# A change to a kernel

A Trainium2 kernel in raw Bass. Each change is traced through the code before it is run; then its result is given, and at the end why.

## The inputs

The reference program's inputs, by name, type and shape:

~~~text
x: float32 [12500, 256]
src: int32 [200000]
dst: int32 [200000]
L0_gnn_W: float32 [256, 256]
L0_gnn_att_src: float32 [4, 64]
L0_gnn_att_dst: float32 [4, 64]
L0_gnn_bias: float32 [256]
L0_gnn_ln_gamma: float32 [256]
L0_gnn_ln_beta: float32 [256]
L0_mix_w_norm1: float32 [256]
L0_mix_w_qkv: float32 [256, 768]
L0_mix_w_out: float32 [256, 256]
L0_mix_b_out: float32 [256]
L0_mix_w_norm2: float32 [256]
L0_ffn_gamma: float32 [256]
L0_ffn_beta: float32 [256]
L0_ffn_Wr: float32 [256, 8]
L0_ffn_br: float32 [8]
L0_ffn_W1: float32 [8, 256, 512]
L0_ffn_b1: float32 [8, 512]
L0_ffn_W2: float32 [8, 512, 256]
L0_ffn_b2: float32 [8, 256]
~~~

## The kernel

This version passes the check below. Parts that the changes do not touch are left out, as marked.

~~~python
import math
from contextlib import ExitStack, contextmanager
import concourse.bass as bass
from concourse import mybir
P = 128
N = 12500
D = 256
E = 200000
TILES = (N + P - 1) // P
TAIL = N - (TILES - 1) * P
NP = TILES * P
GH = 4
# ... lines 13 to 16 left out
SUM = D + GH
ROW = D + 2 * GH
WIDE = D + 4 * GH
G = 4
SPAN = G * P
SUPERS = -(-E // SPAN)
RING = 6
TURN = RING * G
TURNS = -(-SUPERS // RING)
COLS = TURNS * TURN
WINDOWS = TILES
PAIRS = SUPERS + WINDOWS - 1
PAIR_RING = 8
PAIR_HEAD = PAIR_RING
MSGS = 4
# ... lines 32 to 37 stand in the diff
assert all(x * INVERSE >> INVERSE_BITS == x // RING for x in range(SUPERS))
assert PAIRS % PAIR_RING == 0 and PAIRS <= 512 and SUPERS <= 512
EPART = 125
ECOL = E // EPART
NO_NODE = (1 << 15) - 1
CHUNK = 7
CHUNKS = TILES // CHUNK
X_RING = 4
R_RING = 4
assert CHUNKS * CHUNK == TILES and CHUNKS % 2 == 0
SPREAD = 50.0
FAR = 1e30
EXPERTS = 8
HID = 512
HC = HID // P
# ... lines 53 to 58 left out
ROW_RING = 3
# ... lines 60 to 70 left out
RMAX = bass.bass_isa.ReduceOp.max
class Store:
    pass
def allocate(nc, ctx):
    def sb(name, shape, dt=F32):
        return ctx.enter_context(nc.sbuf_tensor(name, shape, dt))
# ... lines 77 to 86 left out
    s.turned = nc.dram_tensor("turned", [CHUNKS * P, CHUNK * D], F32).ap()
# ... lines 88 to 100 left out
    s.ident = sb("ident", [P, P])
# ... lines 102 to 109 left out
    before = nc.snapshot_sems()
# ... lines 111 to 128 left out
def from_item(eng, sem, n, first, value):
    if not isinstance(n, int) or n >= first:
        eng.wait_ge(sem, value)
def fixed(eng, value):
    return value if isinstance(value, int) else eng.snap(value)
# ... lines 134 to 148 left out
def project(nc, s, x, src_table, dst_row, dst, W, att_src, att_dst, gat_bias, w_norm1, w_qkv):
    with ExitStack() as ctx:
        def sb(name, shape, dt=F32):
            return ctx.enter_context(nc.sbuf_tensor(name, shape, dt))
        def psum(name, shape):
            return ctx.enter_context(nc.psum_tensor(name, shape, F32))
        def sem(name):
            return nc.alloc_semaphore(name=name)
# ... lines 157 to 215 left out
        with nc.Block() as block:
            @block.sync
            def _(sp):
                def load(c):
                    full = min((c + 1) * CHUNK, TILES - 1) - c * CHUNK
                    if c >= X_RING:
                        sp.wait_ge(r_ready, (c - X_RING + 1) * CHUNK)
                        sp.wait_ge(stats_done, (c - X_RING + 1) * CHUNK)
                    sp.dma_start(x_in[:, c % X_RING, 0:full, :],
                                 x[c * CHUNK * P:(c * CHUNK + full) * P, :].rearrange("(t p) d -> p t d", p=P)).then_inc(x_loaded[c % X_RING], 16)
                def store(c):
                    sp.wait_ge(rT_ready, (c + 1) * CHUNK)
                    sp.dma_start(s.turned[c * P:(c + 1) * P, :], rT[:, c % 2, :, :].rearrange("p t d -> p (t d)")).then_inc(turned_stored[c % 2], 16)
# ... lines 229 to 232 left out
                load(0)
# ... lines 234 to 237 left out
                for c in range(1, X_RING):
                    load(c)
# ... lines 240 to 249 left out
                for c in range(CHUNKS):
                    if c + X_RING < CHUNKS:
                        load(c + X_RING)
# ... lines 253 to 257 left out
            def _(g):
                g.memset(s.ident[:, :], 0.0).then_inc(ident_set, 1)
                g.wait_ge(ident_set, 1)
                g.affine_select(out=s.ident[:, :], in_=s.ident[:, :], compare_op=ALU.not_equal, fill=1.0,
# ... lines 262 to 280 left out
                while step:
# ... lines 282 to 286 left out
                    g.indirect_dma_start(found[:, :], None, dst_rows,
                                         bass.IndirectOffsetOnAxis(ap=probe[:, :], axis=0)).then_inc(probed, 16)
# ... lines 289 to 403 left out
            def _(act):
# ... lines 405 to 410 left out
                def copy_rT(t):
# ... lines 412 to 416 left out
                    act.activation(rT[:, c % 2, t % CHUNK, :], ps_t[:, t % 2, 0:D], ACT.Copy).then_inc(rT_ready, 1)
                def columns(t):
                    act.wait_ge(h_ready, t + 1)
                    act.activation(s.sums[:, t, D:ROW], ps_h[:, t % 2, D:ROW], ACT.Copy, scale=h_scale[:, t:t + 1]).then_inc(cols_ready, 1)
                    act.activation(s.scores[:, t, :].rearrange("p (a h) -> p a h", a=2),
                                   ps_h[:, t % 2, D:WIDE].rearrange("p (a b) -> p a b", a=2)[:, :, 0:GH],
                                   ACT.Copy, scale=h_scale[:, t:t + 1]).then_inc(cols_ready, 1)
# ... lines 424 to 443 left out
            def _(pe):
                pe.wait_ge(ident_set, 2)
                def transpose_r(t):
# ... lines 447 to 449 left out
                    for c in range(C):
                        mm = pe.transpose(ps_t[:, t % 2, c * P:(c + 1) * P], r[:, t % R_RING, c * P:(c + 1) * P], s.ident[:, :])
                    mm.then_inc(rT_psum, 1)
                def project_h(t):
# ... lines 454 to 459 left out
                    for c in range(C):
                        mm = pe.matmul(ps_h[:, t % 2, 0:WIDE], rT[:, t // CHUNK % 2, t % CHUNK, c * P:(c + 1) * P], w_ext[:, c, :],
                                       start=(c == 0), stop=(c == C - 1))
                    mm.then_inc(h_psum, 1)
                in_turn([transpose_r, project_h], [0, 2], TILES)
def check_inputs(nc, s, plan):
    with ExitStack() as ctx:
        def sb(name, shape, dt=F32):
            return ctx.enter_context(nc.sbuf_tensor(name, shape, dt))
# ... lines 469 to 494 left out
def faulty(eng, s, k):
    return eng.value_load(s.fault[0:1, k:k + 1], min_val=0, max_val=1)
def sort_by_window(nc, s, dst_table):
    with ExitStack() as ctx:
        def sb(name, shape, dt=F32):
            return ctx.enter_context(nc.sbuf_tensor(name, shape, dt))
        def sem(name):
            return nc.alloc_semaphore(name=name)
# ... lines 503 to 505 left out
        window = sb("j_window", [P, COLS])
        before = sb("j_before", [P, P])
        hot = sb("j_hot", [P, P])
# ... lines 509 to 522 left out
        ps_rank = ctx.enter_context(nc.psum_tensor("j_ps_rank", [P, 512], F32))
        ps_count = ctx.enter_context(nc.psum_tensor("j_ps_count", [P, 512], F32))
# ... lines 525 to 527 left out
        hot_ready = sem("j_hot_ready")
# ... lines 529 to 533 left out
        with nc.Block() as block:
# ... lines 535 to 540 left out
            def _(g):
                with g.If(faulty(g, s, 0) != 0):
# ... lines 543 to 546 left out
                    with g.Fori(0, COLS // 2) as i:
                        for u in range(2):
                            g.wait_ge(placed, i * 2 + (u + 1))
                            g.sem_inc(s.wait_seen, 1)
                            g.indirect_dma_start(s.src_placed, bass.IndirectOffsetOnAxis(ap=entry_i[:, :], axis=0),
                                                 src_now[:, :], None).then_inc(scattered[u], 16)
                            g.indirect_dma_start(s.dst_placed, bass.IndirectOffsetOnAxis(ap=pos_i[:, :], axis=0),
# ... lines 554 to 560 left out
            def _(pe):
                with pe.If(faulty(pe, s, 0) != 0):
                    with pe.Fori(0, COLS) as c:
                        pe.wait_ge(hot_ready, c + 1)
                        pe.matmul(ps_count[:, 0:P], s.ones[:, :], hot[:, :], start=True, stop=True).then_inc(counted, 1)
                    pe.wait_ge(masked, 2)
                    with pe.Fori(0, COLS) as c:
                        pe.wait_ge(hot_ready, c + (COLS + 1))
                        pe.matmul(ps_count[:, 0:P], s.ones[:, :], hot[:, :], start=True, stop=True)
                        pe.matmul(ps_rank[:, 0:P], before[:, :], hot[:, :], start=True, stop=True).then_inc(counted, 1)
            @block.vector
            def _(v):
                with v.If(faulty(v, s, 0) != 0):
# ... lines 574 to 578 left out
                    v.tensor_scalar(window[:, :], window_i[:, :], float(P - 1), None, ALU.min).then_inc(step, 1)
                    v.wait_ge(step, 4)
                    def one_hot(c):
                        v.tensor_scalar(hot[:, :], s.row_iota[:, :], window[:, bass.ds(c, 1)], None, ALU.is_equal).then_inc(hot_ready, 1)
# ... lines 583 to 591 left out
                    v.tensor_tensor(own[:, :], start[:, 1:P + 1], s.ident[:, :], ALU.mult).then_inc(step, 1)
# ... lines 593 to 597 left out
                    def place_chunk(c, u, turn, n):
                        one_hot(c)
                        from_item(v, scattered[1 - u], c, 1, turn * 32 + 32 * u)
                        v.tensor_copy(src_now[:, :], every_src[:, bass.ds(c, 1)]).then_inc(placed_parts, 1)
                        v.tensor_copy(dst_now[:, :], every_dst[:, bass.ds(c, 1)]).then_inc(placed_parts, 1)
# ... lines 603 to 605 left out
                        v.tensor_tensor(own[:, :], place[:, :], hot[:, :], ALU.mult).then_inc(step, 1)
# ... lines 607 to 627 left out
def plan_pairs(nc, s, plan):
    with ExitStack() as ctx:
        def sb(name, shape, dt=F32):
            return ctx.enter_context(nc.sbuf_tensor(name, shape, dt))
        def sem(name):
            return nc.alloc_semaphore(name=name)
# ... lines 634 to 637 left out
        after = sb("after", [P, PAIRS])
# ... lines 639 to 642 left out
        ps_window = ctx.enter_context(nc.psum_tensor("plan_ps_window", [P, 512], F32))
        ps_crossed = ctx.enter_context(nc.psum_tensor("plan_ps_crossed", [P, 512], F32))
# ... lines 645 to 651 left out
        with nc.Block() as block:
            @block.sync
            def _(sp):
# ... lines 655 to 661 left out
                sp.dma_start(plan.entry[:, :], s.entry_dram.rearrange("(p c) -> p c", c=PAIR_RING * ENTRY)).then_inc(packed, 16)
                sp.dma_start(plan.window[:, :], s.window_dram.rearrange("(p c) -> p c", c=PAIR_RING)).then_inc(packed, 16)
                sp.dma_start(plan.pairs_before[:, :], s.before_dram.rearrange("(p c) -> p c", c=PAIR_RING)).then_inc(packed, 16)
                sp.wait_ge(packed, 48)
            @block.gpsimd
            def _(g):
                g.wait_ge(plan.index_in[0], 16)
                for q in range(EARLY):
                    for k in range(G):
                        g.indirect_dma_start(plan.rows[:, q, k, :], None, s.node_rows,
                                             bass.IndirectOffsetOnAxis(ap=plan.index[:, 0, q * G + k:q * G + k + 1], axis=0)).then_inc(plan.rows_in[q], 16)
            @block.tensor
            def _(pe):
                pe.wait_ge(masks, 2)
                pe.matmul(ps_window[:, 0:PAIRS], s.ones[0:WINDOWS, :], after[0:WINDOWS, :], start=True, stop=True)
                pe.matmul(ps_crossed[:, 0:SUPERS + 1], s.ones[0:WINDOWS, :], crossed[0:WINDOWS, :], start=True, stop=True).then_inc(counted, 1)
# ... lines 678 to 710 left out
def shift_by_target(nc, s, plan):
    with ExitStack() as ctx:
        def sb(name, shape, dt=F32):
            return ctx.enter_context(nc.sbuf_tensor(name, shape, dt))
        def sem(name):
            return nc.alloc_semaphore(name=name)
        index = sb("l_index", [P, G], I32)
        targets = sb("l_targets", [P, SPAN], I16)
        rows = sb("l_rows", [P, G, ROW])
        away = sb("l_away", [P, G, P])
        wide = sb("l_wide", [P, G, GH, P])
        reach = sb("l_reach", [P, G, GH, P])
        best = sb("l_best", [P, GH, G])
        best_of = sb("l_best_of", [P, GH])
        peaks = sb("l_peaks", [P, TILES, GH])
        ps_wide = ctx.enter_context(nc.psum_tensor("l_ps_wide", [P, G, 512], F32))
# ... lines 727 to 730 left out
        turned = sem("l_turned")
        folded = sem("l_folded")
        STEPS = 3 + 2 * G
        with nc.Block() as block:
            @block.sync
            def _(sp):
                with sp.If(faulty(sp, s, 1) != 0):
                    table = s.src_table.rearrange("(p c) o -> p (c o)", p=P)
                    with sp.Fori(0, PAIRS) as n:
                        past = sp.value_load(plan.entry_row[0:1, bass.ds(n, 1), 2], min_val=1, max_val=SUPERS)
                        sp.wait_ge(folded, n + 1)
                        sp.dma_start(index[:, :], table[:, bass.ds(past * G - G, G)]).then_inc(edges_in, 16)
                        sp.dma_start(targets[:, :], s.dst_row[bass.ds(past * SPAN - SPAN, SPAN), :].rearrange("n o -> (n o)").partition_broadcast(P))\
                          .then_inc(edges_in, 16)
            @block.gpsimd
            def _(g):
                with g.If(faulty(g, s, 1) != 0):
                    with g.Fori(0, PAIRS) as n:
                        g.wait_ge(edges_in, n * 32 + 32)
                        g.sem_inc(s.wait_seen, 1)
                        for k in range(G):
                            g.indirect_dma_start(rows[:, k, :], None, s.node_rows,
                                                 bass.IndirectOffsetOnAxis(ap=index[:, k:k + 1], axis=0)).then_inc(rows_in, 16)
            @block.tensor
            def _(pe):
                with pe.If(faulty(pe, s, 1) != 0):
                    with pe.Fori(0, PAIRS) as n:
                        pe.wait_ge(wide_ready, n + 1)
                        for k in range(G):
                            for h in range(GH):
                                mm = pe.matmul(ps_wide[:, k, h * P:(h + 1) * P], wide[:, k, h, :], s.ident[:, :], start=True, stop=True)
                        mm.then_inc(turned, 1)
            @block.vector
            def _(v):
                with v.If(faulty(v, s, 1) != 0):
                    v.tensor_copy(peaks[:, :, :], s.scores[:, :, 0:GH]).then_inc(folded, 1)
                    with v.Fori(0, PAIRS) as n:
                        w = v.value_load(plan.window_row[0:1, bass.ds(n, 1)], min_val=0, max_val=WINDOWS - 1)
# ... lines 769 to 771 left out
                        v.tensor_scalar(away[:, :, :], targets[:, :].rearrange("p (g n) -> p g n", g=G), plan.node_id[:, bass.ds(n, 1)], -1.0,
                                        ALU.is_equal, ALU.add).then_inc(step, 1)
                        v.wait_ge(rows_in, n * (16 * G) + 16 * G)
                        v.tensor_copy(wide[:, :, :, :],
                                      rows[:, :, D:D + GH].unsqueeze(3).to_broadcast([P, G, GH, P])).then_inc(wide_ready, 1)
                        v.wait_ge(step, m + 1)
                        v.tensor_scalar(away[:, :, :], away[:, :, :], FAR, None, ALU.mult).then_inc(step, 1)
                        v.wait_ge(turned, n + 1)
                        v.wait_ge(step, m + 2)
                        for k in range(G):
                            v.tensor_tensor(reach[:, k, :, :], ps_wide[:, k, :].rearrange("p (h n) -> p h n", h=GH),
                                            away[:, k, :].unsqueeze(1).to_broadcast([P, GH, P]), ALU.add).then_inc(step, 1)
                        v.wait_ge(step, m + (2 + G))
                        for k in range(G):
                            v.tensor_reduce(best[:, :, k:k + 1], reach[:, k, :, :], AX.X, ALU.max).then_inc(step, 1)
                        v.wait_ge(step, m + (2 + 2 * G))
                        v.tensor_reduce(best_of[:, :], best[:, :, :], AX.X, ALU.max).then_inc(step, 1)
                        v.wait_ge(step, m + (3 + 2 * G))
                        mine = peaks[:, bass.ds(w, 1), :].rearrange("p t h -> p (t h)")
# ... lines 791 to 806 left out
    return at
KV_AT = {KV_FIRST + 7 * t // 3: t for t in range(TILES)}
MIX_AT = paced()
assert len(MIX_AT) == TILES
assert len(MIX_AT) == TILES
def attend_edges(nc, s, plan, x, w_out, b_out, out):
    with ExitStack() as ctx:
        def sb(name, shape, dt=F32):
            return ctx.enter_context(nc.sbuf_tensor(name, shape, dt))
        def sem(name):
# ... lines 817 to 823 stand in the diff
        hot = sb("hot", [P, MSGS, SPAN])
        e1 = sb("e1", [P, 2, G, 2 * GH])
        e2 = sb("e2", [P, 2, G, 2 * GH])
        e3 = sb("e3", [P, 2, G, GH])
        e4 = sb("e4", [P, 2, G, GH])
        msg = sb("msg", [P, MSGS, G, SUM])
        blank = sb("c_blank", [P, 1, XW])
        area = sb("area", [P, 10 * D])
        values = sb("values", [P, 2, C, P + 1])
        wo = sb("wo", [P, C, D])
        bout = sb("bout", [1, D])
        bout_parts = sb("bout_parts", [1, PARTS, D], BF16)
        ones_h = sb("ones_h", [1, P], BF16)
        z = sb("z", [P, 2, MH])
        rT = area[:, 0:2 * D].rearrange("p (u n) -> p u n", u=2)
        exps = area[:, 2 * D:4 * D]
        keys = area[:, 4 * D:6 * D].rearrange("p (u n) -> p u n", u=2)
        q_out = area[:, 6 * D:8 * D].rearrange("p (u n) -> p u n", u=2)
        q_in = area[:, 0:2 * D].rearrange("p (u n) -> p u n", u=2)
        x_row = area[:, 2 * D:4 * D].rearrange("p (u n) -> p u n", u=2)
        xn = area[:, 4 * D:6 * D].rearrange("p (u n) -> p u n", u=2)
        hh = area[:, 6 * D:8 * D].rearrange("p (u n) -> p u n", u=2)
        heads = area[:, 8 * D:9 * D]
# ... lines 847 to 854 stand in the diff
        ps_q = ctx.enter_context(nc.psum_tensor("ps_q", [P, 512], F32))
        ps_acc = ctx.enter_context(nc.psum_tensor("ps_acc", [P, 512], F32))
        acc = ps_acc[:, 0:C * (P + 1)].rearrange("p (c n) -> p c n", c=C)
        att = ps_acc[:, 0:C * (P + 4)].rearrange("p (c n) -> p c n", c=C)
        ps_turn = ps_q[:, 0:D]
        ps_out = ps_kv[:, 0:D]
        blank_set = sem("c_blank_set")
        blank_stored = sem("c_blank_stored")
        index_in = plan.index_in
        targets_in = [sem(f"c_targets_in{j}") for j in range(RING)]
        rows_in = plan.rows_in
        arrived = sem("c_arrived")
        slot_free = sem("c_slot_free")
# ... lines 868 to 876 stand in the diff
        e_bounded = sem("c_e_bounded")
        w_ready = sem("c_w_ready")
        den_ready = sem("c_den_ready")
        msg_ready = sem("c_msg_ready")
        sum_psum = sem("c_sum_psum")
        sum_added = sem("c_sum_added")
        self_step = sem("c_self_step")
        self_exp = sem("c_self_exp")
        self_set = sem("c_self_set")
# ... lines 886 to 915 left out
        def in_pairs(steps, lag, at=()):
            for n in range(PAIRS + max(lag)):
                for k, step in enumerate(steps):
                    if 0 <= n - lag[k] < PAIRS:
                        step(n - lag[k], (n - lag[k]) % PAIR_RING)
                for table, late, step in at:
                    if n - late in table:
                        step(table[n - late])
        with nc.Block() as block:
            @block.sync
            def _(sp):
                table = s.src_table.rearrange("(p c) o -> p (c o)", p=P)
                def fetch_targets(q):
                    j = q % RING
                    sp.dma_start(targets[:, j, :], s.dst_row[q * SPAN:(q + 1) * SPAN, :].rearrange("n o -> (n o)").partition_broadcast(P))\
# ... lines 931 to 933 left out
                def track(q):
                    j = q % RING
                    turn = q // RING
                    sp.wait_ge(rows_in[j], turn * (16 * G) + 16 * G)
# ... lines 938 to 942 left out
                    weighed = sp.value_load(plan.pairs_before[before // PAIR_RING:before // PAIR_RING + 1, before % PAIR_RING:before % PAIR_RING + 1],
                                            min_val=1, max_val=PAIRS)
# ... lines 945 to 958 left out
            def _(g):
# ... lines 960 to 963 left out
                def gather(q, m, two_turns):
# ... lines 965 to 972 left out
                    for k in range(G):
                        g.indirect_dma_start(rows[:, j, k, :], None, s.node_rows,
                                             bass.IndirectOffsetOnAxis(ap=index[:, b, j * G + k:j * G + k + 1], axis=0)).then_inc(rows_in[j], 16)
                for m in range(EARLY, UNROLL):
                    gather(m, m, 0)
                with g.Fori(1, LOOPS) as i:
                    for m in range(UNROLL):
                        gather(i * UNROLL + m, m, i)
                for q in range(LOOPS * UNROLL, SUPERS):
# ... lines 982 to 988 stand in the diff
                v.wait_ge(table_step, 2)
# ... lines 990 to 996 stand in the diff
                v.wait_ge(self_step, 1)
                v.scalar_tensor_tensor(self_t[:, :, :], self_w[:, :, :], 0.2, self_w[:, :, :], ALU.mult, ALU.max).then_inc(self_step, 1)
                v.wait_ge(self_step, 2)
                v.tensor_tensor(self_w[:, :, :], self_t[:, :, :], s.shift[:, :, GH:2 * GH], ALU.subtract).then_inc(self_step, 1)
                v.wait_ge(self_step, 3)
                v.tensor_scalar(self_t[:, :, :], self_w[:, :, :], 0.0, None, ALU.min).then_inc(self_step, 1)
                v.memset(values[:, :, :, :], 1.0).then_inc(ones_set, 1)
                v.wait_ge(self_exp, 1)
                v.tensor_copy(s.sums[:, :, D:SUM], self_w[:, :, :]).then_inc(self_set, 1)
                windows = [v.alloc_register(f"window{k}") for k in range(PAIR_RING)]
                slots = [v.alloc_register(f"slot{k}") for k in range(4)]
                arrivals = [v.alloc_register(f"arrival{k}") for k in range(2)]
                unused = v.alloc_register("unused")
                needed = v.alloc_register("needed")
                def slot(j):
                    return v.snap(slots[j % 4], min_val=0, max_val=RING - 1)
                def look_up(n, j):
                    v.load([slots[j % 4], windows[j], arrivals[j % 2], unused],
                           plan.entry[n // PAIR_RING:n // PAIR_RING + 1, 4 * j:4 * j + 4])
                def one_hot(n, j):
# ... lines 1017 to 1029 stand in the diff
                    v.wait_ge(tgt_folded, n + 1)
                    v.tensor_tensor(e2[:, j % 2, :, :], rows[:, bass.ds(here, 1), :, D:ROW].rearrange("p j g k -> p (j g) k"),
                                    e1[:, j % 2, :, :], ALU.add).then_inc(scored, 1)
                def leaky(n, j):
                    v.wait_ge(scored, n + 1)
                    v.tensor_tensor(e3[:, j % 2, :, :], e2[:, j % 2, :, 0:GH], e2[:, j % 2, :, GH:2 * GH], ALU.max).then_inc(e_ready, 1)
                def weigh(n, j):
                    here = slot(j)
                    v.wait_ge(w_ready, n + 1)
                    m = msg[:, j % MSGS, :, :]
                    v.tensor_tensor(m[:, :, 0:D].rearrange("p g (h f) -> p g h f", h=GH),
                                    rows[:, bass.ds(here, 1), :, 0:D].rearrange("p j g (h f) -> p (j g) h f", h=GH),
                                    ps_w[:, 0:G * GH].rearrange("p (g h) -> p g h", g=G).unsqueeze(3).to_broadcast([P, G, GH, GF]), ALU.mult).then_inc(msg_ready, 1)
# ... lines 1043 to 1046 left out
                def add_sum(n, j):
                    w = v.snap(windows[j], min_val=0, max_val=WINDOWS - 1)
                    v.wait_ge(self_set, 1 + min(n + 1, TILES))
                    v.wait_ge(sum_psum, n + 1)
                    from_item(v, sum_added, n, 1, n)
                    dest = s.sums[:, bass.ds(w, 1), 0:SUM].rearrange("p t d -> p (t d)")
# ... lines 1053 to 1061 left out
                def keep_kv(t):
# ... lines 1063 to 1068 left out
                    for q in range(PARTS):
                        v.tensor_copy(bout_parts[:, q, :], bout[:, :]).then_inc(bias_split, 1)
                        if q + 1 < PARTS:
# ... lines 1072 to 1094 left out
                    v.wait_ge(out_psum, t + 1)
                    if t >= 2:
                        v.wait_ge(mixed_stored[u], 16 * (t // 2))
                    v.tensor_tensor(hh[:, u, :], ps_out, xn[:, u, :], ALU.add).then_inc(hh_ready, 1)
                def measure(t):
                    v.wait_ge(hh_ready, t + 1)
                    v.bn_stats(s.mix_stats[:, t, :], hh[:, t % 2, :]).then_inc(s.mix_stat, 1)
                in_pairs([own_row, one_hot, fold, add_sum, score, leaky, weigh, look_up], [0, 1, 2, 6, 2, 2, 3, 0],
                         [(KV_AT, 3, elu), (KV_AT, 6, keep_kv), (MIX_AT, 2, divide), (MIX_AT, 5, add_xn), (MIX_AT, 5, measure)])
# ... lines 1104 to 1112 stand in the diff
                def weights(n, j):
                    act.wait_ge(e_bounded, n + 1)
                    from_item(act, sum_psum, n, MSGS, n - (MSGS - 1))
                    act.activation(msg[:, j % MSGS, :, D:SUM], e4[:, j % 2, :, :], ACT.Exp, scale=-1.0).then_inc(den_ready, 1)
                    from_item(act, msg_ready, n, 1, n)
                    act.activation(ps_w[:, 0:G * GH].rearrange("p (g h) -> p g h", g=G), e4[:, j % 2, :, :], ACT.Exp, scale=-1.0).then_inc(w_ready, 1)
                def load_rT(t):
                    c, i = t // CHUNK, t % CHUNK
                    if t >= 2:
                        act.wait_ge(kv_psum, t - 1)
                    act.dma_start(rT[:, t % 2, :], s.turned[c * P:(c + 1) * P, i * D:(i + 1) * D]).then_inc(rT_in[t % 2], 16)
                def exponents(t):
# ... lines 1125 to 1133 left out
                    act.activation(values[:, u, :, 0:P], ps_kv[:, D:2 * D].rearrange("p (c n) -> p c n", c=C), ACT.Copy).then_inc(v_ready, 1)
                    if t == TILES - 1:
                        act.activation(values[:, u, :, P:P + 1], s.valid[:, t:t + 1].unsqueeze(2).to_broadcast([P, C, 1]), ACT.Copy).then_inc(v_ready, 1)
# ... lines 1137 to 1162 left out
                    act.dma_start(s.residual[t * P:(t + 1) * P, :], xn[:, t % 2, :]).then_inc(xn_stored[t % 2], 16)
                def copy_headsT(t):
                    act.wait_ge(headsT_psum, t + 1)
                    if t >= 1:
                        act.wait_ge(out_psum, t)
                    act.activation(headsT, ps_turn, ACT.Copy).then_inc(headsT_ready, 1)
                def store_hh(t):
                    act.wait_ge(hh_ready, t + 1)
                    act.dma_start(s.mixed[t * P:(t + 1) * P, :], hh[:, t % 2, :]).then_inc(mixed_stored[t % 2], 16)
# ... lines 1172 to 1178 stand in the diff
                          (MIX_AT, -3, load_mix), (MIX_AT, 0, normalise), (MIX_AT, 2, store_xn), (MIX_AT, 3, copy_headsT),
                          (MIX_AT, 6, store_hh)])
                act.wait_ge(blank_stored, 16)
                for u in range(2):
                    act.wait_ge(xn_stored[u], 16 * (TILES // 2))
# ... lines 1184 to 1207 stand in the diff
                    pe.wait_ge(hot_ready, n + 1)
                    from_item(pe, sum_added, n, 2, n - 1)
                    for k in range(G):
                        mm = pe.matmul(ps_sum[:, j % 2, 0:SUM], hot[:, j % MSGS, k * P:(k + 1) * P], msg[:, j % MSGS, k, :],
                                       start=(k == 0), stop=(k == G - 1))
                    mm.then_inc(sum_psum, 1)
                def kv_and_q(t):
                    u = t % 2
                    pe.wait_ge(rT_in[u], 16 * (t // 2 + 1))
# ... lines 1217 to 1222 left out
                    for m in range(C):
                        for c in range(C):
                            mm = pe.matmul(ps_q[:, m * P:(m + 1) * P], s.wq[:, c, m * P:(m + 1) * P], rT[:, u, c * P:(c + 1) * P],
                                           start=(c == 0), stop=(c == C - 1))
                    mm.then_inc(kv_psum, 1)
                def accumulate(t):
# ... lines 1229 to 1231 left out
                    for m in range(C):
                        mm = pe.matmul(acc[:, m, :], keys[:, u, m * P:(m + 1) * P], values[:, u, m, :],
                                       start=False, stop=(t == TILES - 1), skip_group_check=True)
                    mm.then_inc(acc_done, 1)
                def attend(t):
# ... lines 1237 to 1240 left out
                    for c in range(C):
                        mm = pe.matmul(ps_acc[:, c * (P + 4):(c + 1) * (P + 4)], q_in[:, u, c * P:(c + 1) * P], s.kv[:, c, :],
                                       start=True, stop=True)
                    mm.then_inc(attended, 1)
                def turn_heads(t):
# ... lines 1246 to 1248 left out
                    for c in range(C):
                        mm = pe.transpose(ps_turn[:, c * P:(c + 1) * P], heads[:, c * P:(c + 1) * P], s.ident[:, :])
                    mm.then_inc(headsT_psum, 1)
                def project_out(t):
                    u = t % 2
                    if t == 0:
                        pe.wait_ge(weights_in, 32)
                        pe.wait_ge(bias_split, 1 + PARTS)
                    if t >= 1:
                        pe.wait_ge(hh_ready, t)
                    for q in range(PARTS):
                        pe.matmul(ps_out, ones_h[:, :], bout_parts[:, q, :], start=(q == 0), stop=False)
                    pe.wait_ge(headsT_ready, t + 1)
                    for c in range(C):
                        mm = pe.matmul(ps_out, headsT[:, c * P:(c + 1) * P], wo[:, c, :], start=False, stop=(c == C - 1))
                    mm.then_inc(out_psum, 1)
# ... lines 1265 to 1271 stand in the diff
    with ExitStack() as ctx:
        def sb(name, shape, dt=F32):
            return ctx.enter_context(nc.sbuf_tensor(name, shape, dt))
        def psum(name, shape):
            return ctx.enter_context(nc.psum_tensor(name, shape, F32))
        def sem(name):
            return nc.alloc_semaphore(name=name)
        GE = [P, CHUNK, EXPERTS]
        xn = sb("f_xn", [P, 2, CHUNK, D])
# ... lines 1281 to 1329 left out
        earlier = sb("f_earlier", [P, P])
# ... lines 1331 to 1390 left out
        with nc.Block() as block:
            @block.sync
            def _(sp):
                def load(c):
                    u = c % 2
                    full = min((c + 1) * CHUNK, TILES - 1) - c * CHUNK
                    if c >= 2:
                        sp.wait_ge(summed, c - 1)
                        sp.wait_ge(joined, c - 1)
                    for table, into in ((s.residual, xn), (s.mixed, hh)):
                        sp.dma_start(into[:, u, :, :], table[c * CHUNK * P:(c + 1) * CHUNK * P, :].rearrange("(t p) d -> p t d", p=P))\
                          .then_inc(loaded[u], 16)
                    sp.dma_start(x_row[:, u, 0:full, :], x[c * CHUNK * P:(c * CHUNK + full) * P, :].rearrange("(t p) d -> p t d", p=P))\
                      .then_inc(loaded[u], 16)
                    if c == CHUNKS - 1:
                        sp.dma_start(x_row[0:TAIL, u, CHUNK - 1, :], x[N - TAIL:N, :]).then_inc(last_loaded, 16)
# ... lines 1407 to 1411 left out
                load(0)
# ... lines 1413 to 1421 left out
                load(1)
                sp.wait_ge(blank_set, 2)
                sp.dma_start(s.expert_in[EXPERTS * CAP:EXPERTS * CAP + P, :], blank[:, :]).then_inc(blank_stored, 16)
                for c in range(CHUNKS):
                    store(c)
                    if c + 2 < CHUNKS:
                        load(c + 2)
# ... lines 1429 to 1437 left out
                for e in range(EXPERTS):
                    row = sp.value_load(end_row[0:1, e:e + 1], min_val=0, max_val=EXPERTS * CAP - P)
                    sp.dma_start(s.expert_in[bass.ds(row, P), :], blank[:, :]).then_inc(tails_stored, 16)
# ... lines 1441 to 1444 left out
            def _(g):
# ... lines 1446 to 1461 left out
                for c in range(CHUNKS):
# ... lines 1463 to 1472 left out
                    for i in range(CHUNK):
                        count = TAIL if c * CHUNK + i == TILES - 1 else P
                        for k in range(2):
                            g.indirect_dma_start(s.expert_in, bass.IndirectOffsetOnAxis(ap=slot[0:count, j, k, i:i + 1], axis=0),
# ... lines 1477 to 1480 left out
            def _(act):
# ... lines 1482 to 1504 left out
                def make_rows(c):
# ... lines 1506 to 1510 left out
                    for i in range(CHUNK + 1):
# ... lines 1512 to 1515 left out
                        if i >= 1:
                            act.wait_ge(rowsT_psum, t)
                            act.activation(rowsT[:, (t - 1) % 2, :, :], ps_t[:, (t - 1) % 2, 0:D].rearrange("p (c n) -> p c n", c=C), ACT.Copy).then_inc(rowsT_ready, 1)
# ... lines 1519 to 1522 left out
            def _(pe):
# ... lines 1524 to 1530 left out
                def turn_rows(c):
                    if c >= 2:
                        pe.wait_ge(logit_read, c - 1)
                    for i in range(CHUNK + 1):
                        t = c * CHUNK + i
                        if i < CHUNK:
# ... lines 1537 to 1539 left out
                            for k in range(C):
                                mm = pe.transpose(ps_t[:, t % 2, k * P:(k + 1) * P], rows[:, c % ROW_RING, i, k * P:(k + 1) * P], s.ident[:, :])
                            mm.then_inc(rowsT_psum, 1)
                        if i >= 1:
                            pe.wait_ge(rowsT_ready, t)
                            for k in range(C):
                                mm = pe.matmul(ps_l[:, c % 2, (i - 1) * EXPERTS:i * EXPERTS], rowsT[:, (t - 1) % 2, k, :], wr[:, k, :],
                                               start=(k == 0), stop=(k == C - 1))
                    mm.then_inc(logit_psum, 1)
                pe.wait_ge(router_set, C)
                for c in range(C):
                    mm = pe.matmul(ps_fold[:, 0:EXPERTS], beta_wide[:, c, :], wr[:, c, :], start=(c == 0), stop=(c == C - 1))
                mm.then_inc(router_psum, 1)
                pe.wait_ge(consts, 8)
                pe.wait_ge(router_set, 2 * C)
                def fold_bias(c):
# ... lines 1556 to 1560 left out
                    for e in range(k * EXPERTS // 2, (k + 1) * EXPERTS // 2):
                        for h in range(HC):
                            for m in range(C):
                                mm = pe.matmul(ps_fold[:, e * HC + h:e * HC + h + 1], s.w1[:, e, m * HID + h * P:m * HID + (h + 1) * P], beta_col[:, m:m + 1],
                                               start=(m == 0), stop=(m == C - 1))
                    mm.then_inc(fold_psum, 1)
# ... lines 1567 to 1792 left out
def flat(table, t, *cols):
    part = table[(slice(None), bass.ds(t, 1)) + cols]
    return part.rearrange("p t d -> p (t d)") if len(part.shape) == 3 else part
def run_experts(nc, s, b2, out):
    with ExitStack() as ctx:
        def sb(name, shape, dt=F32):
            return ctx.enter_context(nc.sbuf_tensor(name, shape, dt))
        def psum(name):
            return ctx.enter_context(nc.psum_tensor(name, [P, 2, 512], F32))
        def sem(name):
            return nc.alloc_semaphore(name=name)
# ... lines 1804 to 1832 left out
        def expert_registers(eng, name):
            experts = [eng.alloc_register(f"{name}_expert{k}") for k in range(EX_RING)]
            def look_up(n, j, turn):
                if j % 4 == 0:
                    eng.load(experts[j:j + 4], s.expert_of[0:1, bass.ds(n, 4)])
            def expert(j):
                return eng.snap(experts[j], min_val=0, max_val=EXPERTS - 1)
            return look_up, expert
        with nc.Block() as block:
            @block.sync
            def _(sp):
                sp.dma_start(b2_b.rearrange("p e d -> p (e d)"), b2.rearrange("e d -> (e d)").partition_broadcast(P)).then_inc(b2_in, 16)
                sp.sem_inc(adds_done, 1)
                def load(n, j, turn):
                    row = sp.value_load(s.tile_row[0:1, bass.ds(n, 1)], min_val=0, max_val=EXPERTS * CAP)
                    if not isinstance(n, int) or n >= EX_RING:
                        sp.wait_ge(added[j], turn * 16)
                        sp.sem_inc(adds_done, 1)
                    sp.dma_start(rows[:, j, :], s.expert_in[bass.ds(row, P), :]).then_inc(loaded[j], 16)
                in_tiles(sp, [load], [0])
# ... lines 1853 to 1856 left out
            def _(g):
                def add_rows(n, j, turn):
                    before = g.value_load(s.adds_before[0:1, bass.ds(n, 1)], min_val=1, max_val=EX_TILES)
# ... lines 1860 to 1862 left out
                    g.indirect_dma_start(out, bass.IndirectOffsetOnAxis(ap=rows[:, j, D:D + 1].bitcast(I32), axis=0),
# ... lines 1864 to 1868 left out
            def _(pe):
                look_up, expert = expert_registers(pe, "pe")
                pe.wait_ge(s.experts_in, EXPERT_LOADS)
                def turn_rows(n, j, turn):
                    pe.wait_ge(loaded[j], turn * 16 + 16)
                    from_item(pe, rowsT_ready, n, 2, n - 1)
                    for c in range(C):
                        mm = pe.transpose(ps_t[:, j % 2, c * P:(c + 1) * P], rows[:, j, c * P:(c + 1) * P], s.ident[:, :])
                    mm.then_inc(rowsT_psum, 1)
                def up(n, j, turn):
                    pe.wait_ge(w1_ready, n + 1)
                    pe.wait_ge(rowsT_ready, n + 1)
                    from_item(pe, act_ready, n, 2, n - 1)
                    for k in range(HC):
                        for c in range(C):
                            a = c * HID + k * P
                            mm = pe.matmul(ps_hT[:, j % 2, k * P:(k + 1) * P], w1_now[:, j % 2, a:a + P], rowsT[:, j % 2, c, :],
                                           start=(c == 0), stop=(c == C - 1))
                    mm.then_inc(hT_psum, 1)
                def down(n, j, turn):
                    e = expert(j)
                    pe.wait_ge(act_ready, n + 1)
                    from_item(pe, out_ready, n, 2, n - 1)
                    for c in range(HC):
                        mm = pe.matmul(ps_out[:, j % 2, 0:D], actT[:, j % 2, c, :],
                                       s.w2[:, bass.ds(e, 1), c * D:(c + 1) * D].rearrange("p e n -> p (e n)"),
                                       start=(c == 0), stop=(c == HC - 1))
                    mm.then_inc(out_psum, 1)
                in_tiles(pe, [look_up, turn_rows, down, up], [0, 0, 3, 1])
            @block.scalar
            def _(act):
                look_up, expert = expert_registers(act, "act")
                act.wait_ge(s.experts_in, EXPERT_LOADS)
                def gelu(n, j, turn):
                    e = expert(j)
                    act.wait_ge(hT_psum, n + 1)
                    for c in range(HC):
                        ins = act.activation(actT[:, j % 2, c, :], ps_hT[:, j % 2, c * P:(c + 1) * P], ACT.Gelu,
                                             bias=s.b1T[:, bass.ds(e * HC + c, 1)])
# ... lines 1908 to 1910 left out
            def _(v):
# ... lines 1912 to 1917 left out
                def place_w1(n, j, turn):
                    e = expert(j)
                    from_item(v, hT_psum, n, 2, n - 1)
                    v.tensor_copy(w1_now[:, j % 2, :], s.w1[:, bass.ds(e, 1), :].rearrange("p e n -> p (e n)")).then_inc(w1_ready, 1)
                def gate(n, j, turn):
                    v.wait_ge(loaded[j], turn * 16 + 16)
                    v.tensor_scalar(part[:, j:j + 1], rows[:, j, D + 1:D + 2], s.expert_f[:, bass.ds(n, 1)], rows[:, j, D + 2:D + 3],
# ... lines 1925 to 1942 left out
def program(nc, x, src_table, dst_row, dst_table, dst, W, att_src, att_dst, gat_bias, ln_gamma, ln_beta, w_norm1, w_qkv, w_out, b_out, w_norm2,
            gamma, beta, Wr, br, W1, b1, W2, b2, out):
    with ExitStack() as ctx:
        def sb(name, shape, dt=F32):
            return ctx.enter_context(nc.sbuf_tensor(name, shape, dt))
        s = allocate(nc, ctx)
        s.fault = sb("fault", [P, 2], I32)
        s.mix_stats = sb("mix_stats", [P, TILES, 6])
        s.mix_stat = ctx.enter_context(nc.semaphore("mix_stat"))
        s.wait_seen = ctx.enter_context(nc.semaphore("wait_seen"))
        with stage(nc):
            project(nc, s, x, src_table, dst_row, dst, W, att_src, att_dst, gat_bias, w_norm1, w_qkv)
        with stage(nc), ExitStack() as plan_ctx:
            plan = Plan()
            plan.node_id = plan_ctx.enter_context(nc.sbuf_tensor("pair_node_id", [P, PAIRS], F32))
            plan.entry = plan_ctx.enter_context(nc.sbuf_tensor("pair_entry", [PAIRS // PAIR_RING, PAIR_RING * ENTRY], I32))
            plan.window = plan_ctx.enter_context(nc.sbuf_tensor("pair_window", [PAIRS // PAIR_RING, PAIR_RING], I32))
            plan.pairs_before = plan_ctx.enter_context(nc.sbuf_tensor("pairs_before", [(SUPERS + 1) // PAIR_RING, PAIR_RING], I32))
            plan.rows = plan_ctx.enter_context(nc.sbuf_tensor("rows", [P, RING, G, ROW], F32))
            plan.index = plan_ctx.enter_context(nc.sbuf_tensor("index", [P, 2, TURN], I32))
            plan.rows_in = [nc.alloc_semaphore(name=f"c_rows_in{j}") for j in range(RING)]
            plan.index_in = [nc.alloc_semaphore(name=f"c_index_in{b}") for b in range(2)]
            with ExitStack() as row_ctx:
                plan.count = row_ctx.enter_context(nc.sbuf_tensor("count", [P, 512], F32))
                plan.counts_set = nc.alloc_semaphore(name="b_counts_set")
                plan.entry_row = row_ctx.enter_context(nc.sbuf_tensor("entry_row", [1, PAIRS, ENTRY], I32))
                plan.window_row = row_ctx.enter_context(nc.sbuf_tensor("window_row", [1, PAIRS], I32))
                plan.pairs_before_row = row_ctx.enter_context(nc.sbuf_tensor("pairs_before_row", [1, SUPERS + 1], I32))
# ... lines 1971 to 2013 left out
~~~

## The check

Each version is built for the chip and then run in the instruction-level simulator with its race detector on. The run must end, and the outputs must be finite and agree with the reference within bounds. A version can fail by a data race, a semaphore race, a deadlock, NaN or inf, wrong values, a read of memory that it has not written, or a refusal by the build. The simulator fills memory that was never written with NaN and refuses most reads of bytes that still belong to an earlier tile.

## Change 1, to the kernel above

~~~diff
--- before.py
+++ after.py
@@ -32,6 +32,7 @@
 EARLY = 3
 ENTRY = 4
 PARTS = 3
+WIDE_REACH = PARTS * 2 * GH
 INVERSE_BITS = 10
 INVERSE = -(-(1 << INVERSE_BITS) // RING)
 SPAN_BITS = SPAN.bit_length() - 1
@@ -817,7 +818,7 @@
             return nc.alloc_semaphore(name=name)
         targets = sb("targets", [P, RING, SPAN], I16)
         rows, index = plan.rows, plan.index
-        ident_h = sb("ident_h", [P, P], BF16)
+        turn_and_reach = sb("turn_and_reach", [P, 2, P + WIDE_REACH], BF16)
         reach_parts = sb("reach_parts", [P, TILES, PARTS, 2 * GH], BF16)
         self_w = sb("self_w", [P, TILES, GH])
         hotT = sb("hotT", [P, 2, SPAN], BF16)
@@ -847,8 +848,7 @@
         headsT = area[:, 9 * D:10 * D]
         reach = area[:, 0:TILES * 2 * GH].rearrange("p (t k) -> p t k", t=TILES)
         self_t = area[:, 4 * D:4 * D + TILES * GH].rearrange("p (t k) -> p t k", t=TILES)
-        ps_hot = ctx.enter_context(nc.psum_tensor("ps_hot", [P, 1024], BF16))
-        ps_tgt = ctx.enter_context(nc.psum_tensor("ps_tgt", [P, 512], F32))
+        ps_edge = ctx.enter_context(nc.psum_tensor("ps_edge", [P, G, 256], F32))
         ps_w = ctx.enter_context(nc.psum_tensor("ps_w", [P, 512], F32))
         ps_sum = ctx.enter_context(nc.psum_tensor("ps_sum", [P, 2, 512], F32))
         ps_kv = ctx.enter_context(nc.psum_tensor("ps_kv", [P, 512], F32))
@@ -868,9 +868,9 @@
         table_step = sem("c_table_step")
         table_ready = sem("c_table_ready")
         hotT_ready = sem("c_hotT_ready")
-        turned = sem("c_turned")
+        reach_set = sem("c_reach_set")
         hot_ready = sem("c_hot_ready")
-        tgt_psum = sem("c_tgt_psum")
+        edge_psum = sem("c_edge_psum")
         tgt_folded = sem("c_tgt_folded")
         scored = sem("c_scored")
         e_ready = sem("c_e_ready")
@@ -982,7 +982,8 @@
                     gather(q, q % UNROLL, q // UNROLL)
             @block.vector
             def _(v):
-                v.tensor_copy(ident_h[:, :], s.ident[:, :]).then_inc(table_ready, 1)
+                for u in range(2):
+                    v.tensor_copy(turn_and_reach[:, u, 0:P], s.ident[:, :]).then_inc(table_ready, 1)
                 v.tensor_tensor(reach[:, :, 0:GH], s.shift[:, :, 0:GH], s.shift[:, :, GH:2 * GH], ALU.subtract).then_inc(table_step, 1)
                 v.scalar_tensor_tensor(reach[:, :, GH:2 * GH], s.shift[:, :, 0:GH], 0.2, s.shift[:, :, GH:2 * GH],
                                        ALU.mult, ALU.subtract).then_inc(table_step, 1)
@@ -990,7 +991,7 @@
                 for q in range(PARTS):
                     v.tensor_copy(reach_parts[:, :, q, :], reach[:, :, :]).then_inc(table_ready, 1)
                     if q + 1 < PARTS:
-                        v.wait_ge(table_ready, q + 2)
+                        v.wait_ge(table_ready, q + 3)
                         v.tensor_tensor(reach[:, :, :], reach[:, :, :], reach_parts[:, :, q, :], ALU.subtract).then_inc(table_step, 1)
                         v.wait_ge(table_step, q + 3)
                 v.tensor_tensor(self_w[:, :, :], s.scores[:, :, 0:GH], s.scores[:, :, GH:2 * GH], ALU.add).then_inc(self_step, 1)
@@ -1017,13 +1018,16 @@
                     here = slot(j)
                     v.reg_alu(needed, arrivals[j % 2], 1, ALU.max)
                     v.wait_ge(arrived, v.snap(needed, min_val=1, max_val=SUPERS))
-                    from_item(v, tgt_psum, n, 2, n - 1)
+                    from_item(v, edge_psum, n, 2, n - 1)
+                    w = v.snap(windows[j], min_val=0, max_val=WINDOWS - 1)
+                    v.tensor_copy(turn_and_reach[:, j % 2, P:P + WIDE_REACH],
+                                  reach_parts[:, bass.ds(w, 1), :, :].rearrange("p t q k -> p (t q k)")).then_inc(reach_set, 1)
                     v.tensor_scalar(hotT[:, j % 2, :], targets[:, bass.ds(here, 1), :].rearrange("p j n -> p (j n)"),
                                     plan.node_id[:, n:n + 1], None, ALU.is_equal).then_inc(hotT_ready, 1)
                 def fold(n, j):
-                    v.wait_ge(tgt_psum, n + 1)
+                    v.wait_ge(edge_psum, n + 1)
                     v.tensor_reduce(e1[:, j % 2, :, :],
-                                    ps_tgt[:, 0:G * PARTS * 2 * GH].rearrange("p (g q k) -> p g k q", g=G, q=PARTS),
+                                    ps_edge[:, :, P:P + WIDE_REACH].rearrange("p g (q k) -> p g k q", q=PARTS),
                                     AX.X, ALU.add).then_inc(tgt_folded, 1)
                 def score(n, j):
                     here = slot(j)
@@ -1104,9 +1108,9 @@
             @block.scalar
             def _(act):
                 def copy_hot(n, j):
-                    act.wait_ge(turned, n + 1)
+                    act.wait_ge(edge_psum, n + 1)
                     from_item(act, sum_psum, n, MSGS, n - (MSGS - 1))
-                    act.activation(hot[:, j % MSGS, :], ps_hot[:, 0:SPAN], ACT.Copy).then_inc(hot_ready, 1)
+                    act.activation(hot[:, j % MSGS, :].rearrange("p (g n) -> p g n", g=G), ps_edge[:, :, 0:P], ACT.Copy).then_inc(hot_ready, 1)
                 def bound(n, j):
                     act.wait_ge(e_ready, n + 1)
                     act.activation(e4[:, j % 2, :, :], e3[:, j % 2, :, :], ACT.Relu, scale=-1.0).then_inc(e_bounded, 1)
@@ -1172,7 +1176,7 @@
                 act.wait_ge(self_step, 4)
                 act.activation(self_w[:, :, :], self_t[:, :, :], ACT.Exp).then_inc(self_exp, 1)
                 act.wait_ge(blank_set, 2)
-                act.wait_ge(table_ready, 1 + PARTS)
+                act.wait_ge(table_ready, 2 + PARTS)
                 act.dma_start(out[N:N + P, :], blank[:, 0, 0:D]).then_inc(blank_stored, 16)
                 in_pairs([bound, copy_hot, weights], [1, 0, 1],
                          [(KV_AT, -3, load_rT), (KV_AT, 0, exponents), (KV_AT, 3, store_q),
@@ -1184,24 +1188,16 @@
                     act.wait_ge(mixed_stored[u], 16 * (TILES // 2))
             @block.tensor
             def _(pe):
-                pe.wait_ge(table_ready, 1 + PARTS)
-                windows = [pe.alloc_register(f"pe_window{k}") for k in range(4)]
-                def turn_hot(n, j):
+                pe.wait_ge(table_ready, 2 + PARTS)
+                def turn_and_look_up(n, j):
                     pe.wait_ge(hotT_ready, n + 1)
+                    pe.wait_ge(reach_set, n + 1)
                     from_item(pe, hot_ready, n, 1, n)
+                    from_item(pe, tgt_folded, n, 1, n)
                     for k in range(G):
-                        mm = pe.transpose(ps_hot[:, k * P:(k + 1) * P], hotT[:, j % 2, k * P:(k + 1) * P], ident_h[:, :])
-                    mm.then_inc(turned, 1)
-                def target_scores(n, j):
-                    if j % 4 == 0:
-                        pe.load(windows, plan.window[n // PAIR_RING:n // PAIR_RING + 1, j:j + 4])
-                    w = pe.snap(windows[j % 4], min_val=0, max_val=WINDOWS - 1)
-                    from_item(pe, tgt_folded, n, 1, n)
-                    wide = PARTS * 2 * GH
-                    for k in range(G):
-                        mm = pe.matmul(ps_tgt[:, k * wide:(k + 1) * wide], hotT[:, j % 2, k * P:(k + 1) * P],
-                                       reach_parts[:, bass.ds(w, 1), :, :].rearrange("p t q k -> p (t q k)"), start=True, stop=True)
-                    mm.then_inc(tgt_psum, 1)
+                        mm = pe.matmul(ps_edge[:, k, 0:P + WIDE_REACH], hotT[:, j % 2, k * P:(k + 1) * P], turn_and_reach[:, j % 2, :],
+                                       start=True, stop=True)
+                    mm.then_inc(edge_psum, 1)
                 def sum_pair(n, j):
                     pe.wait_ge(msg_ready, n + 1)
                     pe.wait_ge(den_ready, n + 1)
@@ -1265,7 +1261,7 @@
                 pe.wait_ge(blank_set, 2)
                 pe.matmul(ps_acc[:, 0:D], s.ident[:, :], blank[:, 0, 0:D], start=True, stop=False, skip_group_check=True)
                 pe.matmul(ps_acc[:, D:C * (P + 1)], s.ident[:, :], blank[:, 0, D + 1:D + 1 + C], start=False, stop=False, skip_group_check=True)
-                in_pairs([turn_hot, target_scores, sum_pair], [0, 0, 3],
+                in_pairs([turn_and_look_up, sum_pair], [0, 3],
                          [(KV_AT, 3, accumulate), (KV_AT, 0, kv_and_q),
                           (MIX_AT, 4, project_out), (MIX_AT, 2, turn_heads), (MIX_AT, 0, attend)])
 def finish(nc, s, x, ln_gamma, ln_beta, w_norm2, gamma, beta, Wr, br, W1, b1, W2, out):
~~~

### Trace

1. Diff in order.
- Constant `WIDE_REACH = PARTS * 2 * GH` = 24.
- SBUF: `ident_h` [P,128] BF16 goes; `turn_and_reach` [P,2,152] BF16 comes (608 B per partition against 256 B).
- PSUM: `ps_hot` and `ps_tgt` go; `ps_edge` [P,4,256] F32 comes.
- Semaphores: `turned`, `tgt_psum` go; `reach_set`, `edge_psum` come.
- DVE set-up: two identity copies, so `table_ready` starts at 2; the inner wait becomes `q + 3`.
- `one_hot`: adds a copy of `reach_parts` of window `w` into slot `j % 2`, and waits on `edge_psum`.
- `fold`: reads `ps_edge[:, :, 128:152]`.
- `copy_hot`: waits on `edge_psum`, reads `ps_edge[:, :, 0:128]`.
- ACT and PE: `table_ready` waits become 5.
- PE: one step, `turn_and_look_up`, replaces two; its window registers and `plan.window` load go. `in_pairs` gets lags [0, 3].

2. PSUM space and shape. `ps_edge` takes 4·256·4 = 4096 B, two banks. With `ps_w` 1, `ps_sum` 2, `ps_kv` 1, `ps_q` 1, `ps_acc` 1 the total is eight, as before. Matmul k writes bytes 1024k to 1024k+608, so k = 0, 1 stay in the first bank and k = 2, 3 in the second. No output crosses a bank, and 152 columns are below 512.

3. Does `start=True` of k = 1 harm k = 0? The Trainium skill's PSUM page says `first_mm` clears bits over the bank, not data. Each matmul is a complete group with `start=True, stop=True`, so k = 0 has nothing left to accumulate. The numbers survive.

4. Arithmetic. The stationary operand is `hotT[:, j % 2, k*P:(k+1)*P]`, nodes by edges; the moving operand is [identity | reach]. The product is edges by nodes in columns 0 to 127 and edges by 24 in columns 128 to 151. Both operands are BF16 in SBUF with F32 output, legal for TensorE. A one-hot times an identity is exact. `fold` views 24 columns as (q k) = 3 by 8 and reduces q, giving [P,4,8], the shape of `e1[:, j % 2]`. `copy_hot` has [P,4,128] on both sides.

5. Set-up counts. Identity copies bring `table_ready` to 2. The q = 0 copy makes 3 and waits for 3; q = 1 makes 4 and waits for 4; q = 2 makes 5. PE and ACT wait for 2 + 3 = 5, covering both identity halves and the last read of `reach`, whose area ACT later reuses for `rT`. The counts agree.

6. Does DVE now read `reach_parts` before its last part is complete? The q = 2 copy gets no direct DVE wait. It is followed by the `self_w` add, which increments `self_step`, and `v.wait_ge(self_step, 1)`. The PSUM page calls VectorE's queue strict FIFO, so the add completes after the copy. `v.wait_ge(self_exp, 1)` also stands before the first `one_hot`. The RAW is thus separated by completed later instructions.

7. Slot reuse of `turn_and_reach` and `hotT`. For n = 0 and 1 the slots are fresh. For n = 2, `from_item(v, edge_psum, n, 2, n - 1)` waits for 1, so pair 0 has been consumed before slot 0 is rewritten. At n = 100 it waits for 99, meaning pairs 0 to 98 are finished, while the slot was last used by 98. PAIR_RING is 8, even, so `j % 2` is the parity of n. The PE waits `hotT_ready` and `reach_set` at n + 1, so both writes precede its reads.

8. Window value. Is `windows[j]` valid at `one_hot`? `look_up(n)` runs at iteration n, `one_hot(n)` at n + 1. The next load of that register is for n + 8, at iteration n + 8; the last use is `add_sum` at n + 6. The field equals the one `add_sum` uses, so removing the PE load loses no synchronisation for it.

9. PSUM overwrite. `turn_and_look_up(n)` waits `hot_ready` ≥ n and `tgt_folded` ≥ n. For n = 0 there is nothing to wait for; for n = 1 it needs copy 0 and fold 0; for the last pair, PAIRS − 1 of each. Both readers finish before the PE writes either bank. The removed step's `tgt_folded` wait was carried over.

10. Deadlock. PE iteration n needs `fold(n-1)`, on DVE iteration n + 1. That fold needs `edge_psum` n, from PE iteration n − 1; `one_hot(n)` before it needs n − 1. `weigh(n-3)` at DVE iteration n needs `weights(n-3)`, ACT iteration n − 2, whose `copy_hot(n-2)` needs PE iteration n − 2. ACT iteration n already began with `bound(n-1)`, which waits for `leaky(n-1)` after `fold(n-1)`, so delaying `copy_hot(n)` behind that fold adds no edge ACT lacked. For a mix entry at x, `copy_headsT` is ACT x + 3, `project_out` PE x + 4, `add_xn` DVE x + 5; PE x + 4 needs the fold at the head of DVE x + 5, ahead of `add_xn`. No cycle appears in the printed waits.

11. Can ACT and DVE read `ps_edge` together? `copy_hot(n)` and `fold(n)` both wait for `edge_psum` ≥ n + 1. `bound(n-1)` puts ACT after `fold(n-1)`, not after `fold(n)`, and nothing printed orders DVE's fold against ACT's copy. Before, they read different banks; now they read disjoint columns of the same two banks. The PSUM page reports such read pairs as `PSUM_COLLISION` on hardware. As memory accesses they are two reads, which do not conflict by value or bytes. Whether the simulator reports read against read on one bank is not shown. This stays an open hazard.

12. Remaining operands. The new DVE copy is SBUF to SBUF, BF16, with a runtime index already used on this tensor. One ACT or DVE instruction reading two PSUM banks is allowed on trn2. SBUF grows by 352 B; the total cannot be formed. Each new semaphore has a single incrementing engine: DVE for `reach_set`, PE for `edge_psum`.

13. Weighing. Overwrites, slots, counts and shapes close on printed waits. The riskiest new access is the PE rewrite of `ps_edge`, closed by `from_item(pe, hot_ready, n, 1, n)` and `from_item(pe, tgt_folded, n, 1, n)`. The one fault candidate is the concurrent ACT and DVE reads of step 11; if the detector counts bank conflicts between reads, it comes first, as B. A pass is expected, with that reservation.

Verdict before the run: it passes the check (chance of passing: 62 in 100).

### Result

The version failed with a data race.

~~~text
PsumBankConflict: PSUM bank conflict (core 0): Activation READ(ps_edge) and the earlier DVE READ(ps_edge) both use PSUM bank 0, partitions 0-31, and nothing orders them: the earlier instruction is DVE instruction #473 and engine Activation is only synchronized with DVE instructions through #469.
Prior Instruction I-10176 : DVE TensorReduce wait:S[c_edge_psum]>=1 out=[dt.float32@e1_set:[[64, 128], [1, 32]]] in=[dt.float32@ps_edge_set+128:[[1024, 128], [256, 4], [1, 8], [8, 3]]] op=AluOpType.add axis=AxisListType.X  update:S[c_tgt_folded]++1
Current Instruction I-42264 : ACT Activation wait:S[c_edge_psum]>=1 out=[dt.float32@hot_set:[[2048, 128], [1, 512]]] in=[dt.float32@ps_edge_set:[[1024, 128], [256, 4], [1, 128]], 0, 1, 0] func=ActivationFunctionType.Copy  update:S[c_hot_ready]++1
~~~

## Trying a fix

Step 11 found this: DVE #473 is `fold` reading `ps_edge`, the Activation READ is `copy_hot`, both after `c_edge_psum` >= 1, Activation synchronized only through #469. One reader must await the other; `fold` awaiting `hot_ready` fits, because the following `weigh` already needs a later ACT step.

~~~diff
--- before.py
+++ after.py
@@ -1027,4 +1027,5 @@
                 def fold(n, j):
                     v.wait_ge(edge_psum, n + 1)
+                    v.wait_ge(hot_ready, n + 1)
                     v.tensor_reduce(e1[:, j % 2, :, :],
                                     ps_edge[:, :, P:P + WIDE_REACH].rearrange("p g (q k) -> p g k q", q=PARTS),
~~~

`fold(n)` now follows `copy_hot(n)`; the next copy follows a PE write that waits for `tgt_folded`, so both banks have one reader at a time. `copy_hot(n)` needs only `leaky(n-1)`, PE pair n and `sum_pair(n-4)`, none behind `fold(n)`. `turn_and_look_up(n+1)` already required that copy, so no new cycle appears. The chief risk is a separate fault that the early stop hid. Chance of passing: 88 in 100.

The patched version passed the check.

The run confirms that ordering `fold(n)` after `copy_hot(n)` cures the fault; the patched version was not run on a chip. It gives up the overlap of the two reads and leaves the `edge_psum` wait in `fold` implied. The forecast's "needs only" is too narrow: `copy_hot(n)` also queues behind ACT's earlier steps, some with left-out waits. Making `copy_hot(n)` wait for `tgt_folded` at n + 1 would also order the two reads.

## Why change 1 failed

The rule that decides the case is in the PSUM page of the Trainium skill: two engines may not use one bank × quadrant at once, reads against reads included, even at disjoint columns. Before the change ACT read `ps_hot` and DVE read `ps_tgt`, each in its own bank.

The hazard is real on the chip: on trn2 the page measured ScalarE-read with VectorE-read on one bank × quadrant raising `PSUM_COLLISION`, with colliding reads mostly returning wrong data. This kernel on a chip is not run.

The trace in hindsight. Step 11 found the cause, "nothing printed orders DVE's fold against ACT's copy", and even cited the collision rule. It then wrote "As memory accesses they are two reads, which do not conflict by value or bytes" and "Whether the simulator reports read against read on one bank is not shown". Both sentences hold as written, but leaning on them treated the PSUM hazard as an ordinary byte race.

With two equal `edge_psum` waits and two shared banks, the cited rule was enough to make a failure the likelier forecast, though the printed check does not list a bank conflict by name. Step 13 instead weighed it as a reservation and expected a pass.

Step 6 leans on FIFO and on the waited increment of the later `self_w` add, which covers the q = 2 copy. The arithmetic recounts correctly: 608 B, eight banks, 352 B of growth, `table_ready` at 5. The patched version passed, so no second fault was hidden from this check.

To carry over. When a change merges two PSUM tensors that different engines read into one, check that some wait orders those readers against each other: on one bank and quadrant, ScalarE and VectorE reads that nothing orders can collide even at disjoint columns.
